# A change to a kernel

A Trainium2 kernel in Tile. Each change is traced through the code before it is run; then its result is given, and at the end why.

## The inputs

The reference program's inputs, by name, type and shape:

~~~text
L0_attn_x: float32 [16, 256, 128]
L0_attn_W_qkv: float32 [128, 384]
L0_attn_ln_gamma: float32 [8]
L0_attn_ln_beta: float32 [8]
L0_attn_W_proj: float32 [128, 128]
L0_attn_b_proj: float32 [128]
L0_ffn_Wqkv: float32 [6, 128, 3072]
L0_ffn_q_scale: float32 [6, 64]
L0_ffn_k_scale: float32 [6, 64]
L0_ffn_Wo: float32 [6, 1024, 128]
L0_ffn_ln_g: float32 [6, 128]
L0_ffn_ln_b: float32 [6, 128]
L0_ffn_W1: float32 [6, 128, 682]
L0_ffn_b1: float32 [6, 682]
L0_ffn_W2: float32 [6, 341, 128]
L0_ffn_b2: float32 [6, 128]
~~~

## The kernel

This version passes the check below.

~~~python
from contextlib import ExitStack
import numpy as np
import concourse.bass as bass
import concourse.tile as tile
from concourse import mybir
from concourse.masks import make_identity
from concourse._compat import with_exitstack
F32 = mybir.dt.float32
FR = mybir.dt.float32r
HP = mybir.dt.float16
BF = mybir.dt.bfloat16
AF = mybir.ActivationFunctionType
ALU = mybir.AluOpType
AX = mybir.AxisListType
PSUM = bass.MemoryType.PSUM
DEPTH = 6
LAYERS = 6
WB = 2
NV = 4
NSUM = 8
LAG_S, LAG_P, LAG_V, LAG_W = 1, 2, 3, 4
OFF_S, OFF_V, OFF_W, OFF_F = 1.1, 0.16, 0.9, 0.0
LOAD_AT = 9
LASTG = 1
TAIL = True
SPLIT = (2, 3, 2, 1)
SPLIT0 = (2, 2, 2, 1, 1)
USE = dict(p=0, t=1, v=1, s=2, w=3, f=3)
LQ0, LH0, LS0, LO0, LN0 = 2, 4, 6, 7, 9
F0 = (0.3, 0.3, 0.6, 0.4, 0.6, 0.3)
NB = 16
NG = 4
GB = 4
H = 16
EPS = 1e-5
CHUNKS = ((0, 128), (128, 128), (256, 85))
QPRE = 2.0
KPRE = 4.0
MASK = 1e30
VPRE = 16.0
WOPRE = 64.0
WPRE = 64.0
@with_exitstack
def kernel_body(
    ctx: ExitStack,
    tc: tile.TileContext,
    x_in,
    w0,
    g0,
    be0,
    wp0,
    bp0,
    wqkv,
    qsc,
    ksc,
    wo,
    lng,
    lnb,
    w1,
    b1,
    w2,
    b2,
    tabs,
    masks,
    out,
):
    nc = tc.nc
    V, S, G, T = nc.vector, nc.scalar, nc.gpsimd, nc.tensor
    dma = nc.sync.dma_start
    const = ctx.enter_context(tc.tile_pool(name="const", bufs=1))
    dpool = ctx.enter_context(tc.tile_pool(name="dram", bufs=1, space=bass.MemoryType.DRAM))
    ident = const.tile([128, 128], F32, name="ident")
    make_identity(nc, ident)
    onesm = const.tile([128, 128], F32, name="onesm")
    G.memset(onesm, 1.0 / 128.0)
    center = const.tile([128, 128], F32, name="center")
    V.tensor_tensor(center, ident, onesm, ALU.subtract)
    epst = const.tile([128, 1], F32, name="epst")
    G.memset(epst, EPS)
    tiny = const.tile([128, 1], F32, name="tiny")
    G.memset(tiny, 1e-36)
    xg = [const.tile([128, GB, 257], F32, name=f"xg{g}") for g in range(NG)]
    for g in range(NG):
        G.memset(xg[g][64:128, :, 0:1], 0.0)
    r1d = [dpool.tile([128, 8, 128], F32, name=f"r1d{g}") for g in range(NG)]
    wpool = ctx.enter_context(tc.tile_pool(name="wpool", bufs=1))
    w2t = wpool.tile([128, 3, 128], F32, name="w2t")
    G.memset(w2t, 0.0)
    b1t = wpool.tile([128, 2, 3], F32, name="b1t")
    G.memset(b1t, 0.0)
    w1hl = wpool.tile([128, 2, 2, 384], FR, name="w1hl")
    wohl = wpool.tile([128, 2, 8, 128], HP, name="wohl")
    b2t = wpool.tile([128, 1], F32, name="b2t")
    wq = [wpool.tile([128, 2, 512], HP, name=f"wqkv{n}") for n in range(6)]
    tqs = {}
    def load_qkv(i, n):
        raw = wpool.tile([128, 512], F32, name="wraw", bufs=2)
        dma(raw, wqkv[i][:, n * 512 : n * 512 + 512])
        S.activation(wq[n][:, 0], raw, AF.Copy, scale=WPRE)
        V.scalar_tensor_tensor(wq[n][:, 1], raw, WPRE, wq[n][:, 0], ALU.mult, ALU.subtract)
    def load_tq(i):
        tq = wpool.tile([128, 2, 2, 2, 2, 32], F32, name="tq", bufs=2)
        raw = wpool.tile([128, 512], F32, name="wraw", bufs=2)
        tab = raw.rearrange("p (s j f g d) -> p s j f g d", s=2, j=2, f=2, g=2)
        dma(tab, tabs)
        raw = wpool.tile([128, 512], F32, name="wraw", bufs=2)
        for s, src in ((0, qsc), (1, ksc)):
            rep = raw[:, s * 64 : s * 64 + 64]
            dma(rep, src[i].partition_broadcast(128))
            for pt in range(2):
                V.tensor_tensor(
                    tq[:, s, pt],
                    tab[:, s, pt],
                    rep.rearrange("p (f o d) -> p f o d", f=2, o=1).to_broadcast([128, 2, 2, 32]),
                    ALU.mult,
                )
        tqs[i] = tq
    def load_wo(i):
        for hb in range(2):
            rawf = wpool.tile([128, 4, 128], F32, name="wraw", bufs=2)
            dma(rawf, wo[i][:, hb * 4 : hb * 4 + 4])
            S.activation(wohl[:, 0, hb * 4 : hb * 4 + 4], rawf, AF.Copy, scale=WOPRE)
            V.scalar_tensor_tensor(
                wohl[:, 1, hb * 4 : hb * 4 + 4], rawf, WOPRE, wohl[:, 0, hb * 4 : hb * 4 + 4], ALU.mult, ALU.subtract
            )
    def column(dst, src):
        dma(dst, src.rearrange("(f o) -> f o", o=1))
    def load_w1(i, bank):
        gb = wpool.tile([128, 2], F32, name="gb", bufs=1)
        column(gb[:, 0:1], lng[i])
        column(gb[:, 1:2], lnb[i])
        for t in range(2):
            raw = wpool.tile([128, 512], F32, name="wraw", bufs=2)
            G.memset(raw[:, 341:384], 0.0)
            dma(raw[:, 0:341], w1[i][:, t * 341 : t * 341 + 341])
            for n, (a, k) in enumerate(CHUNKS):
                column(b1t[0:k, t, n : n + 1], b1[i][t * 341 + a : t * 341 + a + k])
            pm = bank()
            for n in range(3):
                T.matmul(
                    pm[:, n : n + 1], raw[:, n * 128 : n * 128 + 128], gb[:, 1:2], start=(n == 0), stop=(n == 2)
                )
            V.tensor_tensor(b1t[:, t], b1t[:, t], pm[:, 0:3], ALU.add)
            V.tensor_scalar(raw[:, 0:384], raw[:, 0:384], gb[:, 0:1], None, ALU.mult)
            pm = bank()
            T.matmul(pm[:, 0:384], center, raw[:, 0:384], start=True, stop=True)
            S.copy(raw[:, 0:384], pm[:, 0:384])
            V.tensor_copy(w1hl[:, 0, t], raw[:, 0:384])
            G.tensor_tensor(w1hl[:, 1, t], raw[:, 0:384], w1hl[:, 0, t].bitcast(F32), ALU.subtract)
    def load_w2(i):
        for n, (a, k) in enumerate(CHUNKS):
            dma(w2t[0:k, n], w2[i][a : a + k])
        column(b2t, b2[i])
    S.preload_act_table_set("natural_log_exp_and_others")
    def merge(parts):
        todo = []
        for off, n, gen in parts:
            for c in range(n):
                todo.append(((c + off) / n, len(todo), gen))
        for _, _, gen in sorted(todo, key=lambda e: e[:2]):
            next(gen, None)
    def first_attention(p1, p2, p3, pqp, psp0, pop, pyp, ptp=None):
        ptp = ptp or pyp
        def rsqrt(dst, src, scale):
            if dst.shape[1] != 128:
                S.activation(dst, src, AF.Ln, bias=epst, scale=scale)
                S.activation(dst, dst, AF.Exp, scale=-0.5)
                return
            n = dst.shape[1]
            a = p3.tile([128, n], F32, name=f"rqa{n}")
            b = p3.tile([128, n], F32, name=f"rqb{n}")
            V.tensor_scalar(b, src, scale, EPS, ALU.mult, ALU.add)
            S.activation(a, b, AF.Ln)
            S.activation(a, a, AF.Exp, scale=-0.5)
            V.tensor_tensor(b, b, a, ALU.mult)
            V.tensor_tensor(b, b, a, ALU.mult)
            V.tensor_scalar(b, b, -0.5, 1.5, ALU.mult, ALU.add)
            V.tensor_tensor(dst, b, a, ALU.mult)
        def row_stats(xt, pre):
            mu = p3.tile([128, 4], F32, name=f"{pre}mu")
            rs = p3.tile([128, 4], F32, name=f"{pre}rs")
            sq = p3.tile([128, 128], F32, name="sq0")
            for t in range(4):
                S.activation(sq, xt[:, t], AF.Copy, scale=-1.0 / 128.0, accum_out=mu[:, t : t + 1])
            for t in range(4):
                S.activation(sq, xt[:, t], AF.Square, bias=mu[:, t : t + 1], accum_out=rs[:, t : t + 1])
            rsqrt(rs, rs, 1.0 / 128.0)
            return mu, rs
        U = {}
        class Unit:
            pass
        def load_x(u):
            e = U[u] = Unit()
            e.xt = p3.tile([128, 4, 128], F32, name="xt", bufs=5)
            dma(e.xt, x_in[2 * u : 2 * u + 2].rearrange("b (j t) c -> t (b j) c", j=2))
        w0r = p1.tile([128, 384], F32, name="w0r", bufs=1)
        load_x(0)
        dma(w0r, w0)
        wp = p3.tile([128, 2, 128], F32, name="wp", bufs=1)
        for c in range(2):
            dma(wp[c * 64 : c * 64 + 64], wp0)
        gam = p1.tile([128, 8], F32, name="gam", bufs=1)
        bet = p1.tile([128, 8], F32, name="bet", bufs=1)
        bpt = p3.tile([128, 128], F32, name="bpt", bufs=1)
        dma(gam, g0.partition_broadcast(128))
        dma(bet, be0.partition_broadcast(128))
        dma(bpt, bp0.partition_broadcast(128))
        pm = pqp.tile([128, 512], F32, name="pq")
        T.matmul(pm[:, 0:384], onesm, w0r, start=True, stop=True)
        V.tensor_tensor(w0r, w0r, pm[:, 0:384], ALU.subtract)
        w3 = w0r[:, 0:256].rearrange("p (h d) -> p h d", d=8)
        wm = p1.tile([128, 32], F32, name="wm", bufs=1)
        V.tensor_reduce(wm, w3, AX.X, ALU.add)
        V.tensor_scalar(wm, wm, 0.125, None, ALU.mult)
        V.tensor_tensor(w3, w3, wm.unsqueeze(2).to_broadcast([128, 32, 8]), ALU.subtract)
        w0hl = p1.tile([128, 2, 384], FR, name="w0hl", bufs=1)
        V.tensor_copy(w0hl[:, 0], w0r)
        V.tensor_tensor(w0hl[:, 1], w0r, w0hl[:, 0].bitcast(F32), ALU.subtract)
        NV0 = 12
        v0 = [p3.tile([128, 2, 8, 18], HP, name=f"v0_{t}", bufs=1) for t in range(NV0)]
        for t in range(NV0):
            G.memset(v0[t][:, 0, :, 16:18], 1.0)
            G.memset(v0[t][:, 1, :, 16:18], 0.0)
        def stage_load(u):
            if u:
                load_x(u)
            e = U[u]
            _, e.rs = row_stats(e.xt, "a")
            e.rv = p1.tile([128, 4], F32, name="rv")
            V.tensor_scalar(e.rv, e.rs, VPRE, None, ALU.mult)
            yield
            e.xnt = p1.tile([128, 2, 4, 128], FR, name="xnt")
            pt = ptp.tile([128, 4, 128], F32, name="pt" if ptp is not pyp else "py")
            for t in range(4):
                T.transpose(pt[:, t], e.xt[:, t], ident)
            S.copy(e.xnt[:, 0], pt)
            V.tensor_tensor(e.xnt[:, 1], pt, e.xnt[:, 0].bitcast(F32), ALU.subtract)
            G.tensor_tensor(e.xt, e.xt, bpt.unsqueeze(1).to_broadcast([128, 4, 128]), ALU.add)
            yield
        def stage_qkv(u):
            e = U[u]
            e.qk = p1.tile([128, 4, 256], F32, name="qk")
            for t in range(4):
                pq = pqp.tile([128, 512], F32, name="pq")
                for n, (a, b) in enumerate(((0, 0), (0, 1), (1, 0))):
                    T.matmul(pq[:, 0:384], e.xnt[:, a, t], w0hl[:, b], start=(n == 0), stop=(n == 2))
                S.activation(e.qk[:, t], pq[:, 0:256], AF.Copy, scale=e.rs[:, t : t + 1])
                v = v0[(4 * u + t) % NV0]
                pv = pq[:, 256:384].rearrange("p (m e) -> p m e", m=8)
                rv = e.rv[:, t : t + 1]
                S.activation(v[:, 0, :, 0:16], pv, AF.Copy, scale=rv)
                V.scalar_tensor_tensor(v[:, 1, :, 0:16], pv, rv, v[:, 0, :, 0:16], ALU.mult, ALU.subtract)
                yield
            qk3 = e.qk.rearrange("p t (h d) -> p (t h) d", d=8)
            sq = p1.tile([128, 128, 8], F32, name="sqk")
            S.activation(sq, qk3, AF.Square)
            sm = p1.tile([128, 128], F32, name="sm")
            V.tensor_reduce(sm, sq, AX.X, ALU.add)
            rsqrt(sm, sm, 0.125)
            V.tensor_tensor(qk3, qk3, sm.unsqueeze(2).to_broadcast([128, 128, 8]), ALU.mult)
            G.tensor_tensor(qk3, qk3, gam.unsqueeze(1).to_broadcast([128, 128, 8]), ALU.mult)
            G.tensor_tensor(qk3, qk3, bet.unsqueeze(1).to_broadcast([128, 128, 8]), ALU.add)
            yield
        def stage_heads(u):
            e = U[u]
            e.hl = []
            for s in range(2):
                src = e.qk[:, :, s * 128 : s * 128 + 128].rearrange("p t (h d) -> p t h d", d=8)
                hl = p1.tile([128, 4, 16, 4, 8], HP, name=f"hl{s}")
                for t in range(4):
                    hi, lo = hl[:, t, :, 0], hl[:, t, :, 2 if s else 1]
                    S.copy(hi, src[:, t])
                    G.tensor_tensor(lo, src[:, t], hi, ALU.subtract)
                    if s:
                        V.tensor_copy(hl[:, t, :, 1:4:2], hl[:, t, :, 0:3:2])
                    else:
                        V.tensor_copy(hl[:, t, :, 2:4], hl[:, t, :, 0:2])
                tr = p2.tile([128, 4, 4, 128], HP, name=f"tr{s}")
                nc.sync.dma_start_transpose(
                    tr.rearrange("p t i q -> p (t i) q"), hl.rearrange("p t h a d -> p (t h a d)")
                )
                e.hl.append(tr)
                yield
        def stage_soft(u, n2):
            e = U[u]
            p0 = p2.tile([128, 2, 8, 128], F32, name="p0")
            for n in range(2):
                t = 2 * n2 + n
                for jj in range(2):
                    ps = psp0.tile([128, 4, 2, 64], F32, name="ps")
                    for i in range(4):
                        for c in range(2):
                            cols = slice(64 * c, 64 * c + 64)
                            for vp in range(2):
                                r = slice(64 * jj + 32 * vp, 64 * jj + 32 * vp + 32)
                                T.matmul(
                                    ps[64 * vp : 64 * vp + 64, i, c],
                                    e.hl[0][r, t, i, cols],
                                    e.hl[1][r, t, i, cols],
                                    start=True,
                                    stop=True,
                                )
                    nm = p2.tile([128, 8], F32, name="nm0", bufs=4)
                    psf = ps.rearrange("p i c k -> p (i c) k")
                    V.tensor_reduce(nm, psf, AX.X, ALU.max)
                    V.tensor_tensor(
                        p0[:, n, 4 * jj : 4 * jj + 4].rearrange("p i (c k) -> p (i c) k", c=2),
                        psf,
                        nm.unsqueeze(2).to_broadcast([128, 8, 64]),
                        ALU.subtract,
                    )
                    yield
            e.pt = {}
            for n in range(2):
                pf = p0[:, n]
                S.activation(pf, pf, AF.Exp)
                ph = p2.tile([128, 2, 8, 128], HP, name="ph")
                S.copy(ph[:, 0], pf)
                G.tensor_tensor(ph[:, 1], pf, ph[:, 0], ALU.subtract)
                e.pt[n] = p3.tile([128, 16, 128], HP, name="pt0", bufs=3)
                nc.sync.dma_start_transpose(e.pt[n], ph.rearrange("p l m k -> p (l m k)"))
                yield
        def stage_out(u, n2):
            e = U[u]
            for n in range(2):
                t = 2 * n2 + n
                pt0 = e.pt[n]
                v = v0[(4 * u + t) % NV0]
                o0 = p3.tile([128, 2, 8, 8], F32, name="o0")
                for c in range(2):
                    r = slice(64 * c, 64 * c + 64)
                    po = pop.tile([128, 8, 18], F32, name="po")
                    for gm in range(8):
                        p = gm % 4 * 2 + gm // 4
                        for q, (a, b) in enumerate(((0, 0), (0, 1), (1, 0))):
                            T.matmul(po[:, p], pt0[r, a * 8 + gm], v[r, b, p], start=(q == 0), stop=(q == 2))
                    rc = p3.tile([128, 8], F32, name="rc0")
                    V.reciprocal(rc, po[:, :, 16])
                    for hp in range(2):
                        h = slice(64 * hp, 64 * hp + 64)
                        V.tensor_tensor(
                            o0[h, c],
                            po[h, :, hp * 8 : hp * 8 + 8],
                            rc[h].unsqueeze(2).to_broadcast([64, 8, 8]),
                            ALU.mult,
                        )
                yield
                py = pyp.tile([128, 512], F32, name="py")
                T.transpose(py[:, 0:128], o0.rearrange("p c a b -> p (c a b)"), ident)
                ot0 = p3.tile([128, 128], F32, name="ot0")
                S.copy(ot0, py[:, 0:128])
                py = pyp.tile([128, 512], F32, name="py")
                for c in range(2):
                    r = slice(64 * c, 64 * c + 64)
                    for hp in range(2):
                        T.matmul(
                            py[r, 0:128],
                            ot0[r, hp * 64 : hp * 64 + 64],
                            wp[r, hp],
                            start=(hp == 0),
                            stop=(hp == 1),
                        )
                V.scalar_tensor_tensor(e.xt[:, t], py[:, 0:128], 1.0 / VPRE, e.xt[:, t], ALU.mult, ALU.add)
                yield
        def stage_norm(u):
            e = U[u]
            g, hb = divmod(u, 2)
            dma(r1d[g][:, 4 * hb : 4 * hb + 4], e.xt)
            mu, rs = row_stats(e.xt, "b")
            xn = p3.tile([128, 4, 128], F32, name="xn")
            V.tensor_tensor(mu, mu, rs, ALU.mult)
            for t in range(4):
                S.activation(xn[:, t], e.xt[:, t], AF.Identity, bias=mu[:, t : t + 1], scale=rs[:, t : t + 1])
            yield
            pt = ptp.tile([128, 4, 128], F32, name="pt" if ptp is not pyp else "py")
            for t in range(4):
                T.transpose(pt[:, t], xn[:, t], ident)
            pb = pt.rearrange("p (b j) t -> p b (j t)", j=2)
            S.copy(xg[g][0:64, 2 * hb : 2 * hb + 2, 0:256], pb[0:64])
            S.copy(xg[g][64:128, 2 * hb : 2 * hb + 2, 1:257], pb[64:128])
            yield
        NU = 8
        for k in range(2 * NU + LN0):
            parts = []
            for lag, step, off, n, stage in (
                (0, 2, F0[0], 2, stage_load),
                (LH0, 2, F0[1], 2, stage_heads),
                (LQ0, 2, F0[2], 5, stage_qkv),
                (LS0, 1, F0[3], 6, stage_soft),
                (LO0, 1, F0[4], 4, stage_out),
                (LN0, 2, F0[5], 2, stage_norm),
            ):
                m, n2 = divmod(k - lag, 2)
                if 0 <= m < NU and (step == 1 or n2 == 0):
                    parts.append((off, n, stage(m, n2) if step == 1 else stage(m)))
            merge(parts)
            if LAYERS and LOAD_AT < k < LOAD_AT + 7:
                load_qkv(0, k - LOAD_AT - 1)
            if LAYERS and k == LOAD_AT + 7:
                load_tq(0)
                load_wo(0)
                load_w1(0, lambda: pqp.tile([128, 512], F32, name="pq"))
                load_w2(0)
    def layernorm_half(sq, dst, src, bank):
        pm = bank()
        n = src.shape[1]
        T.matmul(pm.rearrange("p (b t) -> p b t", b=n), center, src, start=True, stop=True)
        S.activation(sq, pm, AF.Square)
        pm = bank()
        T.matmul(pm, onesm, sq, start=True, stop=True)
        S.activation(sq, pm, AF.Ln, bias=epst)
        S.activation(sq, sq, AF.Exp, scale=-0.5)
        V.tensor_tensor(
            dst.rearrange("p (b t) -> p b t", b=n), src, sq.rearrange("p (b t) -> p b t", b=n), ALU.mult
        )
    with ExitStack() as st:
        fas = [st.enter_context(tc.tile_pool(name=f"fa{n}", bufs=2)) for n in range(3)]
        fps = [
            st.enter_context(tc.tile_pool(name=f"fp{n}", bufs=k, space=PSUM)) for n, k in enumerate(SPLIT0)
        ]
        first_attention(*fas, *fps)
    banks = [ctx.enter_context(tc.tile_pool(name=f"bank{n}", bufs=k, space=PSUM)) for n, k in enumerate(SPLIT)]
    def bank(kind):
        n = USE[kind]
        return banks[n].tile([128, 512], F32, name=f"bank{n}")
    front = ctx.enter_context(tc.tile_pool(name="front", bufs=WB))
    keep = ctx.enter_context(tc.tile_pool(name="keep", bufs=1))
    work = ctx.enter_context(tc.tile_pool(name="work", bufs=WB))
    identr = keep.tile([128, 128], FR, name="identr")
    V.tensor_copy(identr, ident)
    identb = keep.tile([128, 128], BF, name="identb")
    V.tensor_copy(identb, ident)
    maskf = keep.tile([128, 2, 64], F32, name="maskf")
    dma(maskf, masks)
    maskb = keep.tile([128, 2, 64], BF, name="maskb")
    V.tensor_copy(maskb, maskf)
    vbs = [keep.tile([128, 2, 8, 65], F32, name=f"vb{n}") for n in range(NV)]
    for n in range(NV):
        G.memset(vbs[n][:, :, :, 64:65], WPRE / VPRE)
    vw0 = [keep.tile([128, 8, 65], F32, name=f"vw0_{n}") for n in range(4)]
    for n in (0, 2):
        G.memset(vw0[n], 0.0)
    tiles = {}
    total = LAYERS * 32
    class Tl:
        pass
    def stage_x(t):
        i, r = divmod(t, 32)
        g, r = divmod(r, 8)
        b, j = divmod(r, 2)
        d = tiles[t] = Tl()
        d.t, d.i, d.g, d.b, d.j = t, i, g, b, j
        if j == 0:
            xhl = front.tile([128, 2, 2, 4, 32], HP, name="xhl", bufs=2)
            xb = xg[g][:, b, 0:256].rearrange("p (j w t) -> p j w t", j=2, w=4)[:, :, ::-1]
            S.copy(xhl[:, 0], xb)
            G.tensor_tensor(xhl[:, 1], xb, xhl[:, 0], ALU.subtract)
            d.xhl = xhl.rearrange("p a j s t -> p a j (s t)")
        else:
            d.xhl = tiles[t - 1].xhl
    turns = []
    def turn(k):
        for f in turns[:k]:
            f()
        del turns[:k]
    def turned(src, dst, mb):
        hold = []
        def one(m):
            if m == 0:
                hold.append(bank("t").rearrange("p (m q) -> p m q", q=128))
            tc.keep_in_program_order(T.transpose(hold[0][:, m], src[:, m], ident))
            if m == 3:
                S.copy(dst[:, mb * 4 : mb * 4 + 4], hold[0])
        turns.extend((lambda m=m: one(m)) for m in range(4))
    def project(d, n):
        pp = bank("p")
        for q, (a, c) in enumerate(((0, 0), (0, 1), (1, 0))):
            mm = T.matmul(pp, d.xhl[:, a, d.j], wq[n][:, c], start=(q == 0), stop=(q == 2))
            if q:
                tc.keep_in_program_order(mm)
            turn(2 if q == 1 else 1)
        if d.t % 32 == 31 and d.i + 1 < LAYERS:
            load_qkv(d.i + 1, n)
        return pp
    def stage_p(t):
        d = tiles[t]
        tq = tqs[d.i]
        d.nat = {}
        for s in (1, 0):
            r = front.tile([128, 16], F32, name="r", bufs=3)
            mcs = []
            for hb in range(2):
                pp = project(d, 2 * s + hb)
                p4 = pp.rearrange("p (h f d) -> p h f d", f=2, d=32)
                prod = front.tile([128, 8, 2, 2, 32], F32, name="mc", bufs=2)
                V.tensor_tensor(
                    prod,
                    p4.unsqueeze(3).to_broadcast([128, 8, 2, 2, 32]),
                    tq[:, s, d.j].unsqueeze(1).to_broadcast([128, 8, 2, 2, 32]),
                    ALU.mult,
                )
                mc = front.tile([128, 8, 64], F32, name="sum", bufs=NSUM)
                m2 = prod.rearrange("p h f g d -> p h f (g d)")
                sq = front.tile([128, 8, 64], F32, name="sq")
                S.activation(sq, pp.rearrange("p (h d) -> p h d", d=64), AF.Square)
                V.tensor_reduce(r[:, hb * 8 : hb * 8 + 8], sq, AX.X, ALU.add)
                G.tensor_tensor(mc, m2[:, :, 0], m2[:, :, 1], ALU.add)
                mcs.append(mc)
                if hb == 0:
                    yield
            S.activation(r, r, AF.Ln, bias=tiny)
            S.activation(r, r, AF.Exp, scale=-0.5)
            G.tensor_scalar(r, r, 1e12 / WPRE, None, ALU.min)
            for hb in range(2):
                mc = mcs[hb]
                rb = r[:, hb * 8 : hb * 8 + 8]
                G.tensor_tensor(mc, mc, rb.unsqueeze(2).to_broadcast([128, 8, 64]), ALU.mult)
            d.nat[s] = mcs
            yield
        d.vb = vb = vbs[t % NV]
        for hb in range(2):
            pp = project(d, 4 + hb)
            S.copy(
                vb[:, :, hb * 4 : hb * 4 + 4, 0:64],
                pp.rearrange("p (m a d) -> p a m d", a=2, d=64),
            )
            if hb == 0:
                yield
        d.v31 = work.tile([128, 8, 65], F32, name="v31", bufs=4)
        d.vw2 = work.tile([128, 8, 65], F32, name="vw2", bufs=4)
        d.vw0 = vw0[t % 4]
        dma(d.v31[64:128], vb[0:64, 1])
        dma(d.v31[0:64], vb[64:128, 0])
        for a in range(2):
            dma(d.vw2[64 * a : 64 * a + 64], vb[32:96, a])
            dma(d.vw0[64 * a : 64 * a + 32], vb[96:128, a])
            if d.j:
                dma(d.vw0[64 * a + 32 : 64 * a + 64], tiles[t - 1].vb[0:32, a])
        yield
    def line_up(t):
        if 0 <= t - LAG_S < total:
            d = tiles[t - LAG_S]
            d.kt = front.tile([128, 8, 128], F32, name="kt", bufs=4)
            d.qt = front.tile([128, 8, 128], F32, name="qt", bufs=2)
            for s, dst in ((1, d.kt), (0, d.qt)):
                for hb in range(2):
                    turned(d.nat[s][hb].rearrange("p (m a) d -> p m (a d)", a=2), dst, hb)
        if 0 <= t - LAG_P < total:
            d = tiles[t - LAG_P]
            d.pt = work.tile([128, 8, 128], F32, name="pt", bufs=2)
            for mb in range(2):
                turned(d.p[:, mb * 4 : mb * 4 + 4].rearrange("p m a k -> p m (a k)"), d.pt, mb)
    def stage_s(t):
        d = tiles[t]
        pss = []
        for a in range(2):
            ps = bank("s").rearrange("p (m k) -> p m k", k=64)
            T.matmul(
                ps,
                identb,
                maskb[:, d.j].unsqueeze(1).to_broadcast([128, 8, 64]),
                start=True,
                stop=False,
                skip_group_check=True,
            )
            pss.append(ps)
        for m in range(8):
            for s in range(4):
                for a in range(2):
                    r = slice(64 * a, 64 * a + 64)
                    q = slice(32 * s, 32 * s + 32)
                    n = 2 if s < 3 else 1
                    T.matmul(
                        pss[a][q, m, 0 : 32 * n],
                        d.qt[r, m, q],
                        d.kt[r, m, 32 * s : 32 * s + 32 * n],
                        start=False,
                        stop=False,
                        skip_group_check=True,
                    )
                if s == 3 and d.j:
                    for a in range(2):
                        r = slice(64 * a, 64 * a + 64)
                        T.matmul(
                            pss[a][q, m, 32:64],
                            d.qt[r, m, q],
                            tiles[t - 1].kt[r, m, 0:32],
                            start=False,
                            stop=False,
                            skip_group_check=True,
                        )
        nms = []
        for a in range(2):
            nm = work.tile([128, 8], FR, name="nm", bufs=4)
            V.tensor_reduce(nm, pss[a], AX.X, ALU.max, negate=True)
            nms.append(nm)
        yield
        d.p = work.tile([128, 8, 2, 64], F32, name="p", bufs=2)
        for a in range(2):
            T.matmul(
                pss[a],
                identr,
                nms[a].unsqueeze(2).to_broadcast([128, 8, 64]),
                start=False,
                stop=True,
                skip_group_check=True,
            )
            S.activation(d.p[:, :, a], pss[a], AF.Exp)
        yield
    def drain():
        for _ in range(6):
            turn(4)
            yield
    def stage_v(t):
        d = tiles[t]
        ohl = work.tile([128, 2, 8, 2, 64], HP, name="ohl", bufs=2)
        vv = {
            (0, 0): d.vb[:, 0],
            (2, 1): d.vb[:, 1],
            (0, 1): d.v31,
            (2, 0): d.v31,
            (1, 0): d.vw2,
            (1, 1): d.vw2,
            (3, 0): d.vw0,
            (3, 1): d.vw0,
        }
        for mb in range(2):
            po = [bank("v")[:, 0:260].rearrange("p (m d) -> p m d", d=65) for a in range(2)]
            for m in range(4):
                for s in range(4):
                    for a in range(2):
                        r = slice(64 * a, 64 * a + 64)
                        q = slice(32 * s, 32 * s + 32)
                        mm = mb * 4 + m
                        T.matmul(po[a][q, m], d.pt[r, mm, q], vv[s, a][r, mm], start=True, stop=True)
            of = work.tile([128, 4, 2, 64], F32, name="of", bufs=2)
            for a in range(2):
                rc = work.tile([128, 4], F32, name="rc", bufs=4)
                V.reciprocal(rc, po[a][:, :, 64])
                V.tensor_tensor(
                    of[:, :, a], po[a][:, :, 0:64], rc.unsqueeze(2).to_broadcast([128, 4, 64]), ALU.mult
                )
            h = slice(mb * 4, mb * 4 + 4)
            S.copy(ohl[:, 0, h], of)
            G.tensor_tensor(ohl[:, 1, h], of, ohl[:, 0, h], ALU.subtract)
            if mb:
                d.ot = work.tile([128, 2, 8, 128], HP, name="ot", bufs=2)
                nc.sync.dma_start_transpose(
                    d.ot.rearrange("p l m q -> p (l m) q"), ohl.rearrange("p l m a d -> p (l m a d)")
                )
            yield
    def stage_w(t):
        d = tiles[t]
        py = bank("w")
        n = 0
        for m in range(8):
            for l, e in ((0, 0), (0, 1), (1, 0)):
                T.matmul(py[:, 0:128], wohl[:, e, m], d.ot[:, l, m], start=(n == 0), stop=(n == 23))
                n += 1
        yv = py[:, 0:128].rearrange("p (s t) -> p s t", t=32)
        for a in range(2):
            r = slice(64 * a, 64 * a + 64)
            c0 = 128 * d.j + a
            xv = xg[d.g][r, d.b, c0 : c0 + 128].rearrange("p (w t) -> p w t", t=32)[:, ::-1]
            V.scalar_tensor_tensor(xv, yv[r], 1.0 / (VPRE * WOPRE), xv, ALU.mult, ALU.add)
        if t % 32 == 31 and d.i + 1 < LAYERS:
            load_wo(d.i + 1)
        yield
    def emit_out(b, nb):
        g, k = divmod(b, GB)
        n = 2 * nb
        pool, name, bufs = (front, "sum", NSUM) if b >= NB - 2 else (work, "of", 2)
        r1 = pool.tile([128, 4, 128], F32, name=name, bufs=bufs)[:, 0:n]
        dma(r1, r1d[g][:, 2 * k : 2 * k + n])
        pool, name, bufs = (front, "sum", NSUM) if b >= NB - 2 else (work, "gt", 1)
        yt = pool.tile([128, 12 if name == "gt" else 4, 128], F32, name=name, bufs=bufs)[:, 0:n]
        for a in range(2):
            r = slice(64 * a, 64 * a + 64)
            pm = bank("p")[:, 0:256].rearrange("p (t c) -> p t c", c=64)[:, 0:n]
            for t in range(n):
                c0 = t % 2 * 128 + a
                T.transpose(pm[:, t], xg[g][r, k + t // 2, c0 : c0 + 128], ident[r, r])
            V.tensor_tensor(yt[:, :, r], pm, r1[:, :, r], ALU.add)
        dma(out[b : b + nb].rearrange("b (j t) c -> t (b j) c", j=2), yt)
    def stage_f(i, b, nb):
        last = i == LAYERS - 1
        final = b + nb == NB
        w = 256 * nb
        turn = []
        def psum():
            kind = "f"
            if last and b == NB - 1:
                turn.append(0)
                kind = "tvf"[len(turn) % 3]
            elif last and b >= NB - 2 * LASTG:
                kind = "p"
            return bank(kind)[:, 0:w]
        g, k = divmod(b, GB)
        if last and b == NB - 1:
            xhl = front.tile([128, 2, 512], FR, name="mc", bufs=2)[:, :, 0:w]
            xf = front.tile([128, 512], F32, name="sum", bufs=NSUM)[:, 0:w]
        else:
            xhl = work.tile([128, 2, 512], FR, name="xnhl", bufs=1)[:, :, 0:w]
            xf = None
        gt = work.tile([128, 3, 512], F32, name="gt", bufs=1)[:, :, 0:w]
        if xf is None:
            xf = gt[:, 1]
        layernorm_half(gt[:, 0], xf, xg[g][:, k : k + nb, 0:256], psum)
        S.copy(xhl[:, 0], xf)
        V.tensor_tensor(xhl[:, 1], xf, xhl[:, 0].bitcast(F32), ALU.subtract)
        yield
        def proj(t, n):
            pm = psum()
            for q, (a, c) in enumerate(((0, 0), (0, 1), (1, 0))):
                T.matmul(pm, w1hl[:, c, t, n * 128 : n * 128 + 128], xhl[:, a], start=(q == 0), stop=(q == 2))
            return pm
        for n in range(3):
            pm = proj(1, n)
            S.activation(gt[:, n], pm, AF.Identity, bias=b1t[:, 1, n : n + 1])
            if n < 2:
                yield
        gi = S.activation(gt, gt, AF.Gelu)
        if not (last and final):
            with tc.issue_after(gi.ins), tc.high_priority():
                S.preload_act_table_set("natural_log_exp_and_others")
        yield
        for n in range(3):
            pm = proj(0, n)
            V.scalar_tensor_tensor(gt[:, n], pm, b1t[:, 0, n : n + 1], gt[:, n], ALU.add, ALU.mult)
            if n < 2:
                yield
        if final and not last:
            load_w1(i + 1, lambda: bank("f"))
        yield
        pm = psum()
        for n in range(3):
            T.matmul(pm, w2t[:, n], gt[:, n], start=(n == 0), stop=(n == 2))
        yv = pm.rearrange("p (b t) -> p b t", b=nb)
        for a in range(2):
            r = slice(64 * a, 64 * a + 64)
            xv = xg[g][r, k : k + nb, a : a + 256]
            V.scalar_tensor_tensor(xv, yv[r], b2t[r], xv, ALU.add, ALU.add)
        if final and not last:
            load_w2(i + 1)
        if last:
            emit_out(b, nb)
        yield
    ffn = None
    for t in range(total + LAG_W + 8 if LAYERS else 0):
        if t == 0:
            stage_x(0)
        if t + 1 < total:
            if (t + 1) % 32 == 0:
                load_tq((t + 1) // 32)
            stage_x(t + 1)
        line_up(t)
        parts = []
        if t >= total:
            parts.append((0.0, 6, drain()))
        for lag, off, n, stage in (
            (0, 0.0, 6, stage_p),
            (LAG_S, OFF_S, 2, stage_s),
            (LAG_V, OFF_V, 2, stage_v),
            (LAG_W, OFF_W, 1, stage_w),
        ):
            if 0 <= t - lag < total:
                parts.append((off, n, stage(t - lag)))
        f = t - LAG_W - 4
        if TAIL and f == total - 6:
            parts.append((OFF_F, 8, stage_f(LAYERS - 1, NB - 2, 1)))
        if TAIL and f == total - 4:
            ffn = stage_f(LAYERS - 1, NB - 1, 1)
        elif 0 <= f < total and f % 4 == 0:
            ffn = stage_f(f // 32, f // 4 % 8 * 2, 2)
        if ffn:
            parts.append((OFF_F, 2, ffn))
        merge(parts)
    if not LAYERS:
        for hg in range(2 * NG):
            emit_out(2 * hg, 2)
def _constants():
    f = np.float32
    half = np.arange(0, 64, 2, dtype=f)
    inv_freq = (f(1.0) / np.power(f(10000.0), (half / f(64)).astype(f))).astype(f)
    t = np.arange(256, dtype=f)
    ang = (t[:, None] * inv_freq[None, :]).astype(f)
    cos = np.cos(ang.astype(np.float64))
    sin = np.sin(ang.astype(np.float64))
    base = ((half + f(0.4 * 64)) / f(1.4 * 64)).astype(f).astype(np.float64)
    power = ((t - 128) / 16).astype(np.float64)
    scale = base[None, :] ** power[:, None]
    tabs = np.zeros((128, 2, 2, 2, 2, 32), f)
    order = np.concatenate([np.arange(32 * w, 32 * w + 32) for w in (3, 2, 1, 0)])
    for pt in range(2):
        rows = pt * 128 + order
        for s in range(2):
            m = scale[rows] * QPRE if s == 0 else KPRE / scale[rows]
            tabs[:, s, pt, 0, 0] = tabs[:, s, pt, 1, 1] = cos[rows] * m
            tabs[:, s, pt, 0, 1] = sin[rows] * m
            tabs[:, s, pt, 1, 0] = -sin[rows] * m
    i = np.arange(32)[:, None]
    k = np.arange(32)[None, :]
    both = np.concatenate([k > i, k < i], 1)
    first = np.concatenate([k > i, k < 32 + 0 * i], 1)
    masks = np.stack([np.concatenate([both] * 3 + [last]) for last in (first, both)], 1)
    return {"tabs": tabs, "masks": np.where(masks, -MASK, 0.0).astype(f)}
_INS = [
    "L0_attn_x",
    "L0_attn_W_qkv",
    "L0_attn_ln_gamma",
    "L0_attn_ln_beta",
    "L0_attn_W_proj",
    "L0_attn_b_proj",
    "L0_ffn_Wqkv",
    "L0_ffn_q_scale",
    "L0_ffn_k_scale",
    "L0_ffn_Wo",
    "L0_ffn_ln_g",
    "L0_ffn_ln_b",
    "L0_ffn_W1",
    "L0_ffn_b1",
    "L0_ffn_W2",
    "L0_ffn_b2",
]
_OUTS = [((16, 256, 128), "float32")]
def kernel(**inputs):
    import concourse.bacc as _bacc
    from concourse.bass_utils import run_bass_kernel_spmd as _run
    nc = _bacc.Bacc("TRN2", target_bir_lowering=False, num_devices=1)
    arrays, args = {}, []
    def add(name, a):
        a = np.ascontiguousarray(a)
        arrays[name] = a
        args.append(nc.dram_tensor(name, a.shape, mybir.dt.from_np(a.dtype), kind="ExternalInput").ap())
    for name in _INS:
        a = np.asarray(inputs[name])
        if name == "L0_attn_W_proj":
            a = a.reshape(8, 2, 8, 128).transpose(0, 2, 1, 3).reshape(64, 2, 128)
        if name == "L0_ffn_Wo":
            a = a.reshape(DEPTH, 8, 128, 128).transpose(0, 2, 1, 3)
        add(f"in_{name}_dram", a)
    for name, a in _constants().items():
        add(f"const_{name}_dram", a)
    for i, (shape, dtype) in enumerate(_OUTS):
        dt = mybir.dt.from_np(np.dtype(dtype))
        args.append(nc.dram_tensor(f"out_{i}_dram", shape, dt, kind="ExternalOutput").ap())
    with tile.TileContext(nc, schedule_with_timeline_sim=True) as tc:
        kernel_body(tc, *args)
    r = _run(nc, [arrays], core_ids=[0])
    got = tuple(r.results[0][f"out_{i}_dram"] for i in range(len(_OUTS)))
    return got[0]
~~~

## The check

Each version is built for the chip and then run in the instruction-level simulator with its race detector on. The run must end, and the outputs must be finite and agree with the reference within bounds. A version can fail by a data race, a semaphore race, a deadlock, NaN or inf, wrong values, a read of memory that it has not written, or a refusal by the build. The simulator fills memory that was never written with NaN and refuses most reads of bytes that still belong to an earlier tile. Tile gives a tile its slot at its first write; tiles of one tag take their slots in the order in which the code first writes them, while other ready work may be reordered; a deadlock over slots is found when the kernel is built.

## Change 1, to the kernel above

~~~diff
--- before.py
+++ after.py
@@ -18,8 +18,9 @@
 WB = 2
 NV = 4
 NSUM = 8
-LAG_S, LAG_P, LAG_V, LAG_W = 1, 2, 3, 4
-OFF_S, OFF_V, OFF_W, OFF_F = 1.1, 0.16, 0.9, 0.0
+LAG_S, LAG_P, LAG_V, LAG_W = 1, 2, 3, 5
+AT_P = tuple(c / 6 for c in range(6))
+AT_E, AT_V, AT_W, AT_S, AT_F = (0.05, 0.21), (0.1, 0.43), (0.26,), (0.72,), (0.23, 0.55, 0.9)
 LOAD_AT = 9
 LASTG = 1
 TAIL = True
@@ -40,6 +41,8 @@
 VPRE = 16.0
 WOPRE = 64.0
 WPRE = 64.0
+W1PRE = 32.0
+W1PRE = 32.0
 @with_exitstack
 def kernel_body(
     ctx: ExitStack,
@@ -88,7 +91,7 @@
     G.memset(w2t, 0.0)
     b1t = wpool.tile([128, 2, 3], F32, name="b1t")
     G.memset(b1t, 0.0)
-    w1hl = wpool.tile([128, 2, 2, 384], FR, name="w1hl")
+    w1hl = wpool.tile([128, 2, 2, 384], HP, name="w1hl")
     wohl = wpool.tile([128, 2, 8, 128], HP, name="wohl")
     b2t = wpool.tile([128, 1], F32, name="b2t")
     wq = [wpool.tile([128, 2, 512], HP, name=f"wqkv{n}") for n in range(6)]
@@ -141,15 +144,20 @@
                     pm[:, n : n + 1], raw[:, n * 128 : n * 128 + 128], gb[:, 1:2], start=(n == 0), stop=(n == 2)
                 )
             V.tensor_tensor(b1t[:, t], b1t[:, t], pm[:, 0:3], ALU.add)
+            if t == 0:
+                V.tensor_scalar(b1t[:, 0], b1t[:, 0], W1PRE, None, ALU.mult)
             V.tensor_scalar(raw[:, 0:384], raw[:, 0:384], gb[:, 0:1], None, ALU.mult)
             pm = bank()
             T.matmul(pm[:, 0:384], center, raw[:, 0:384], start=True, stop=True)
             S.copy(raw[:, 0:384], pm[:, 0:384])
-            V.tensor_copy(w1hl[:, 0, t], raw[:, 0:384])
-            G.tensor_tensor(w1hl[:, 1, t], raw[:, 0:384], w1hl[:, 0, t].bitcast(F32), ALU.subtract)
+            S.activation(w1hl[:, 0, t], raw[:, 0:384], AF.Copy, scale=W1PRE)
+            V.scalar_tensor_tensor(
+                w1hl[:, 1, t], raw[:, 0:384], W1PRE, w1hl[:, 0, t], ALU.mult, ALU.subtract
+            )
     def load_w2(i):
         for n, (a, k) in enumerate(CHUNKS):
             dma(w2t[0:k, n], w2[i][a : a + k])
+        V.tensor_scalar(w2t, w2t, 1.0 / W1PRE, None, ALU.mult)
         column(b2t, b2[i])
     S.preload_act_table_set("natural_log_exp_and_others")
     def merge(parts):
@@ -159,6 +167,24 @@
                 todo.append(((c + off) / n, len(todo), gen))
         for _, _, gen in sorted(todo, key=lambda e: e[:2]):
             next(gen, None)
+    def merge_at(parts):
+        todo = [(at, k, gen) for k, (places, gen) in enumerate(parts) for at in places]
+        for _, _, gen in sorted(todo, key=lambda e: e[:2]):
+            next(gen, None)
+    last_pe = []
+    def pin(made):
+        if last_pe:
+            tc.add_manual_dep(
+                made.ins,
+                last_pe[0].name,
+                mybir.DependencyInfo(mybir.DependencyClass.NoSync, mybir.DependencyReason.DATA),
+                reason="pin",
+            )
+        last_pe[:] = [made.ins]
+    def mul(*args, **how):
+        pin(T.matmul(*args, **how))
+    def flip(*args):
+        pin(T.transpose(*args))
     def first_attention(p1, p2, p3, pqp, psp0, pop, pyp, ptp=None):
         ptp = ptp or pyp
         def rsqrt(dst, src, scale):
@@ -401,18 +427,6 @@
                 load_wo(0)
                 load_w1(0, lambda: pqp.tile([128, 512], F32, name="pq"))
                 load_w2(0)
-    def layernorm_half(sq, dst, src, bank):
-        pm = bank()
-        n = src.shape[1]
-        T.matmul(pm.rearrange("p (b t) -> p b t", b=n), center, src, start=True, stop=True)
-        S.activation(sq, pm, AF.Square)
-        pm = bank()
-        T.matmul(pm, onesm, sq, start=True, stop=True)
-        S.activation(sq, pm, AF.Ln, bias=epst)
-        S.activation(sq, sq, AF.Exp, scale=-0.5)
-        V.tensor_tensor(
-            dst.rearrange("p (b t) -> p b t", b=n), src, sq.rearrange("p (b t) -> p b t", b=n), ALU.mult
-        )
     with ExitStack() as st:
         fas = [st.enter_context(tc.tile_pool(name=f"fa{n}", bufs=2)) for n in range(3)]
         fps = [
@@ -468,16 +482,14 @@
         def one(m):
             if m == 0:
                 hold.append(bank("t").rearrange("p (m q) -> p m q", q=128))
-            tc.keep_in_program_order(T.transpose(hold[0][:, m], src[:, m], ident))
+            flip(hold[0][:, m], src(m), ident)
             if m == 3:
                 S.copy(dst[:, mb * 4 : mb * 4 + 4], hold[0])
         turns.extend((lambda m=m: one(m)) for m in range(4))
     def project(d, n):
         pp = bank("p")
         for q, (a, c) in enumerate(((0, 0), (0, 1), (1, 0))):
-            mm = T.matmul(pp, d.xhl[:, a, d.j], wq[n][:, c], start=(q == 0), stop=(q == 2))
-            if q:
-                tc.keep_in_program_order(mm)
+            mul(pp, d.xhl[:, a, d.j], wq[n][:, c], start=(q == 0), stop=(q == 2))
             turn(2 if q == 1 else 1)
         if d.t % 32 == 31 and d.i + 1 < LAYERS:
             load_qkv(d.i + 1, n)
@@ -544,18 +556,19 @@
             d.qt = front.tile([128, 8, 128], F32, name="qt", bufs=2)
             for s, dst in ((1, d.kt), (0, d.qt)):
                 for hb in range(2):
-                    turned(d.nat[s][hb].rearrange("p (m a) d -> p m (a d)", a=2), dst, hb)
+                    nat = d.nat[s][hb].rearrange("p (m a) d -> p m (a d)", a=2)
+                    turned(lambda m, nat=nat: nat[:, m], dst, hb)
         if 0 <= t - LAG_P < total:
             d = tiles[t - LAG_P]
             d.pt = work.tile([128, 8, 128], F32, name="pt", bufs=2)
             for mb in range(2):
-                turned(d.p[:, mb * 4 : mb * 4 + 4].rearrange("p m a k -> p m (a k)"), d.pt, mb)
+                turned(lambda m, mb=mb: d.p[:, mb * 4 + m].rearrange("p a k -> p (a k)"), d.pt, mb)
     def stage_s(t):
         d = tiles[t]
         pss = []
         for a in range(2):
             ps = bank("s").rearrange("p (m k) -> p m k", k=64)
-            T.matmul(
+            mul(
                 ps,
                 identb,
                 maskb[:, d.j].unsqueeze(1).to_broadcast([128, 8, 64]),
@@ -570,7 +583,7 @@
                     r = slice(64 * a, 64 * a + 64)
                     q = slice(32 * s, 32 * s + 32)
                     n = 2 if s < 3 else 1
-                    T.matmul(
+                    mul(
                         pss[a][q, m, 0 : 32 * n],
                         d.qt[r, m, q],
                         d.kt[r, m, 32 * s : 32 * s + 32 * n],
@@ -581,7 +594,7 @@
                 if s == 3 and d.j:
                     for a in range(2):
                         r = slice(64 * a, 64 * a + 64)
-                        T.matmul(
+                        mul(
                             pss[a][q, m, 32:64],
                             d.qt[r, m, q],
                             tiles[t - 1].kt[r, m, 0:32],
@@ -594,10 +607,14 @@
             nm = work.tile([128, 8], FR, name="nm", bufs=4)
             V.tensor_reduce(nm, pss[a], AX.X, ALU.max, negate=True)
             nms.append(nm)
-        yield
+        d.scores = pss, nms
+        yield
+    def stage_e(t):
+        d = tiles[t]
+        pss, nms = d.scores
         d.p = work.tile([128, 8, 2, 64], F32, name="p", bufs=2)
         for a in range(2):
-            T.matmul(
+            mul(
                 pss[a],
                 identr,
                 nms[a].unsqueeze(2).to_broadcast([128, 8, 64]),
@@ -606,10 +623,11 @@
                 skip_group_check=True,
             )
             S.activation(d.p[:, :, a], pss[a], AF.Exp)
-        yield
+            yield
     def drain():
-        for _ in range(6):
-            turn(4)
+        for c in range(6):
+            if len(turns) > 4 * (5 - c):
+                turn(4)
             yield
     def stage_v(t):
         d = tiles[t]
@@ -632,7 +650,7 @@
                         r = slice(64 * a, 64 * a + 64)
                         q = slice(32 * s, 32 * s + 32)
                         mm = mb * 4 + m
-                        T.matmul(po[a][q, m], d.pt[r, mm, q], vv[s, a][r, mm], start=True, stop=True)
+                        mul(po[a][q, m], d.pt[r, mm, q], vv[s, a][r, mm], start=True, stop=True)
             of = work.tile([128, 4, 2, 64], F32, name="of", bufs=2)
             for a in range(2):
                 rc = work.tile([128, 4], F32, name="rc", bufs=4)
@@ -655,7 +673,7 @@
         n = 0
         for m in range(8):
             for l, e in ((0, 0), (0, 1), (1, 0)):
-                T.matmul(py[:, 0:128], wohl[:, e, m], d.ot[:, l, m], start=(n == 0), stop=(n == 23))
+                mul(py[:, 0:128], wohl[:, e, m], d.ot[:, l, m], start=(n == 0), stop=(n == 23))
                 n += 1
         yv = py[:, 0:128].rearrange("p (s t) -> p s t", t=32)
         for a in range(2):
@@ -679,7 +697,7 @@
             pm = bank("p")[:, 0:256].rearrange("p (t c) -> p t c", c=64)[:, 0:n]
             for t in range(n):
                 c0 = t % 2 * 128 + a
-                T.transpose(pm[:, t], xg[g][r, k + t // 2, c0 : c0 + 128], ident[r, r])
+                flip(pm[:, t], xg[g][r, k + t // 2, c0 : c0 + 128], ident[r, r])
             V.tensor_tensor(yt[:, :, r], pm, r1[:, :, r], ALU.add)
         dma(out[b : b + nb].rearrange("b (j t) c -> t (b j) c", j=2), yt)
     def stage_f(i, b, nb):
@@ -697,32 +715,45 @@
             return bank(kind)[:, 0:w]
         g, k = divmod(b, GB)
         if last and b == NB - 1:
-            xhl = front.tile([128, 2, 512], FR, name="mc", bufs=2)[:, :, 0:w]
+            xhl = front.tile([128, 2, 2, 512], HP, name="mc", bufs=2)[:, :, 0, 0:w]
             xf = front.tile([128, 512], F32, name="sum", bufs=NSUM)[:, 0:w]
         else:
-            xhl = work.tile([128, 2, 512], FR, name="xnhl", bufs=1)[:, :, 0:w]
+            xhl = work.tile([128, 2, 512], HP, name="xnhl", bufs=1)[:, :, 0:w]
             xf = None
         gt = work.tile([128, 3, 512], F32, name="gt", bufs=1)[:, :, 0:w]
         if xf is None:
             xf = gt[:, 1]
-        layernorm_half(gt[:, 0], xf, xg[g][:, k : k + nb, 0:256], psum)
+        src, sq = xg[g][:, k : k + nb, 0:256], gt[:, 0]
+        pm = psum()
+        mul(pm.rearrange("p (b t) -> p b t", b=nb), center, src, start=True, stop=True)
+        S.activation(sq, pm, AF.Square)
+        yield
+        pm = psum()
+        mul(pm, onesm, sq, start=True, stop=True)
+        S.activation(sq, pm, AF.Ln, bias=epst)
+        S.activation(sq, sq, AF.Exp, scale=-0.5)
+        V.tensor_tensor(
+            xf.rearrange("p (b t) -> p b t", b=nb), src, sq.rearrange("p (b t) -> p b t", b=nb), ALU.mult
+        )
         S.copy(xhl[:, 0], xf)
-        V.tensor_tensor(xhl[:, 1], xf, xhl[:, 0].bitcast(F32), ALU.subtract)
+        V.tensor_tensor(xhl[:, 1], xf, xhl[:, 0], ALU.subtract)
+        yield
         yield
         def proj(t, n):
             pm = psum()
             for q, (a, c) in enumerate(((0, 0), (0, 1), (1, 0))):
-                T.matmul(pm, w1hl[:, c, t, n * 128 : n * 128 + 128], xhl[:, a], start=(q == 0), stop=(q == 2))
+                mul(pm, w1hl[:, c, t, n * 128 : n * 128 + 128], xhl[:, a], start=(q == 0), stop=(q == 2))
             return pm
         for n in range(3):
             pm = proj(1, n)
-            S.activation(gt[:, n], pm, AF.Identity, bias=b1t[:, 1, n : n + 1])
+            S.activation(gt[:, n], pm, AF.Identity, bias=b1t[:, 1, n : n + 1], scale=1.0 / W1PRE)
             if n < 2:
                 yield
         gi = S.activation(gt, gt, AF.Gelu)
         if not (last and final):
             with tc.issue_after(gi.ins), tc.high_priority():
                 S.preload_act_table_set("natural_log_exp_and_others")
+        yield
         yield
         for n in range(3):
             pm = proj(0, n)
@@ -734,7 +765,7 @@
         yield
         pm = psum()
         for n in range(3):
-            T.matmul(pm, w2t[:, n], gt[:, n], start=(n == 0), stop=(n == 2))
+            mul(pm, w2t[:, n], gt[:, n], start=(n == 0), stop=(n == 2))
         yv = pm.rearrange("p (b t) -> p b t", b=nb)
         for a in range(2):
             r = slice(64 * a, 64 * a + 64)
@@ -756,25 +787,26 @@
         line_up(t)
         parts = []
         if t >= total:
-            parts.append((0.0, 6, drain()))
-        for lag, off, n, stage in (
-            (0, 0.0, 6, stage_p),
-            (LAG_S, OFF_S, 2, stage_s),
-            (LAG_V, OFF_V, 2, stage_v),
-            (LAG_W, OFF_W, 1, stage_w),
+            parts.append((AT_P, drain()))
+        for lag, places, stage in (
+            (0, AT_P, stage_p),
+            (LAG_P, AT_E, stage_e),
+            (LAG_V, AT_V, stage_v),
+            (LAG_W, AT_W, stage_w),
+            (LAG_S, AT_S, stage_s),
         ):
             if 0 <= t - lag < total:
-                parts.append((off, n, stage(t - lag)))
+                parts.append((places, stage(t - lag)))
         f = t - LAG_W - 4
         if TAIL and f == total - 6:
-            parts.append((OFF_F, 8, stage_f(LAYERS - 1, NB - 2, 1)))
+            parts.append(([c / 12 for c in range(12)], stage_f(LAYERS - 1, NB - 2, 1)))
         if TAIL and f == total - 4:
             ffn = stage_f(LAYERS - 1, NB - 1, 1)
         elif 0 <= f < total and f % 4 == 0:
             ffn = stage_f(f // 32, f // 4 % 8 * 2, 2)
         if ffn:
-            parts.append((OFF_F, 2, ffn))
-        merge(parts)
+            parts.append((AT_F, ffn))
+        merge_at(parts)
     if not LAYERS:
         for hg in range(2 * NG):
             emit_out(2 * hg, 2)
~~~

### Trace

1. Hunks in order.
   - Constants: `LAG_W` 4→5, and new `AT_*` placement tuples.
   - `W1PRE` is defined twice with the same value.
   - `w1hl` becomes HP; `load_w1` scales b1 half 0 and w1 by 32; `load_w2` divides w2t by 32.
   - `merge_at` is added, with `pin`/`mul`/`flip`, which chain PE instructions.
   - `layernorm_half` is removed and inlined in `stage_f`.
   - `turned` takes a callable.
   - `stage_s` is split, with the exponent moving to `stage_e` at `LAG_P`=2.
   - `drain` takes turns conditionally.
   - `stage_v`, `stage_w`, `emit_out` and `stage_f` use the pinned calls.
   - `xhl` becomes HP (tags xnhl, mc), and `stage_f` gets more yields.
   - The main loop uses `merge_at`; the tail is placed at c/12.

2. Scaling of w1, b1 and w2. Does the factor 32 cancel? Half 1: `scale=1.0 / W1PRE` with bias `b1t[:, 1]` unscaled gives pm/32+b. Half 0: pm is 32·val, b1t[:,0] is 32·b, and the product meets w2t/32. Padding rows of w2t are zeros from the memset and stay zero. Each layer's DMA rewrites rows 0:k before the multiply, so the factor does not compound. Padded b1t columns receive pm=0 because `raw[:, 341:384]` is zeroed. The values agree.

3. fp16 operands. `S.activation(w1hl[:, 0, t], raw..., scale=W1PRE)` and the scalar_tensor_tensor residual have the same form as `load_qkv`. Both matmul operands are HP. For `b == NB - 1`, the mc tile is 2·2·512·2 = 4096 bytes, equal to prod's 1024·4 = 4096, and `[:, :, 0, 0:w]` has shape [128,2,w]. xnhl shrinks. Nothing illegal appears here.

4. Attention placement, iteration t. `line_up(t)` queues 8 kt, 8 qt and 8 pt turns, and each of six projects takes 4. The kt/qt turns end with project 3 at 0.5. `stage_s(t-1)` at 0.72 reads them afterwards. The pt turns run at 0.667 and 0.833, and `d.p` of t-2 is written by `stage_e` at 0.05 and 0.21. The callable delays reading `d.p` until then, and `d` in `line_up` last names tile t-2. Both "s" banks are taken at 0.72 and released by `stage_e` in the next iteration at 0.05/0.21, before the next 0.72. This holds together.

5. `stage_v(t-3)` at 0.1 reads pt finished at 0.833 of iteration t-1. `vbs` has 4 tiles, so tile t at 0.667 writes a tile other than t-3's. `ot` has 2 slots: tiles t-5 and t-4 occupy them, and `stage_w(t-5)` at 0.26 reads before `stage_v(t-3)` needs a slot at 0.43. No fault.

6. Bank 3 has one buffer, shared by kinds "w" and "f". Each `stage_w` finishes its py with the V reads in one segment, and each psum in `stage_f` is consumed in its own segment. PE pinning follows the same program order as the slot order, so no cycle forms there.

7. Segments of `stage_f`:
   - 1: center matmul and Square.
   - 2: onesm matmul to xhl.
   - 3: empty.
   - 4, 5, 6: proj(1, 0..2), with Gelu in 6.
   - 7: empty.
   - 8, 9, 10: proj(0, 0..2).
   - 11: w2 matmul, update and `emit_out`.

   Four iterations of three `AT_F` places give 12 calls, enough for 11 yields. A pair starting at t=f+9 comes after `stage_w` of tile f+3 in iteration f+8. Its xg update lands in iteration f+12, before `stage_x` of the next layer at f+31.

8. The tail, total=192. f = t-9.
   - f=184, at t=193, starts the pair b=12,13; it gets calls 1–3 at t=193, 4–6 at 194, 7–9 at 195 and 10–12 at 196.
   - f=186=total-6, at t=195, starts `stage_f(LAYERS - 1, NB - 2, 1)`, b=14, with all 12 calls at 0, 1/12, … 11/12.

   So b=14 begins while pair 12 still has segments 8–11 to run: 8 at 0.55 and 9 at 0.9 of t=195, then 10 and 11 at t=196.

9. Do the two generators share a slot? Both execute `gt = work.tile([128, 3, 512], F32, name="gt", bufs=1)`; only xhl and xf are diverted, and only for `b == NB - 1`. Pair 12's gt still holds the Gelu result, is written in segments 8–10, and is last read by `mul(pm, w2t[:, n], gt[:, n], ...)` in segment 11. The first write of b=14's gt is `S.activation(sq, pm, AF.Square)` with `sq = gt[:, 0]`, in segment 1 at t=195. With one slot, that Square waits for pair 12's gt to be released, so for pair 12's w2 matmul.

10. Could pair 12's PE work run ahead to release it? In the version before, the same overlap existed (pair at t=192..195, tail at 194), but its FFN matmuls were plain `T.matmul`, free to be reordered ahead. Now each goes through `pin`, which ties the new instruction to `last_pe[0]`. At t=195 the code emits b=14's `mul(pm, onesm, sq, ...)` at 1/12 = 0.083, before pair 12's segment 8 at 0.55. So the chain is:
    - pair 12's w2 matmul (t=196) follows b=14's onesm matmul through the pins;
    - the onesm matmul needs sq from Square;
    - Square needs the single gt slot;
    - the slot needs pair 12's w2 matmul.

    The ring is closed.

11. Does another line open the ring? The psum kind differs ("p" for b=14, "f" for b=12), which affects banks only. `work` has WB=2, but the tile names `bufs=1`. `tc.issue_after`/`high_priority` concern only the table preload. A NoSync edge adds no semaphore, yet it fixes the PE order, and the Trainium skill's TensorE page has matmuls start and complete in program order, so a later matmul cannot overtake the blocked one. Nothing opens it.

12. Remaining places. `drain` at t≥192: at t=192, 24 turns give 4 per call; at t=193 the 8 pt turns are taken when `8 > 4*(5-c)`, so c=4 and 5, after `stage_e` wrote p. `emit_out` for pair 12 takes another gt tile, queued behind b=14's; that adds to the same knot and makes no separate fault.

13. Weighing: the arithmetic, shapes and attention hand-offs close. The one-slot gt tag against the pinned PE order at t=195 forms a cycle that depends on no timing. The forecast is that the build finds a deadlock over slots before any value is computed. The residual doubt is whether the manual edges bind in the direction read here.

Verdict before the run: it deadlocks (chance of passing: 8 in 100).

### Result

The version deadlocked.

~~~text
DeadlockException: Deadlock detected!
Tile gt_68604 (needed by I-68607, InstActivation from kernel.py::729) is waiting for a slot of tag 'gt' (without tag= or offset=, a tile's tag is its name) of pool 'work' (bufs=1); all of that tag's slots are held by gt_68375.
If the tiles on a line above must be live at the same time, raise bufs= for their tag or give some of them another tag.
  line 879, in kernel: with tile.TileContext(nc, schedule_with_timeline_sim=True) as tc:
~~~

## Trying a fix

Steps 8 to 10 found it: gt_68604 is the tail's `gt`, whose Square at kernel.py::729 needs the one slot that gt_68375, the pair 12 tile, holds until its w2 matmul, pinned later. `xnhl`, also `bufs=1`, overlaps likewise, so starting the tail after pair 12 cures both.

~~~diff
--- before.py
+++ after.py
@@ -799,6 +799,6 @@
                 parts.append((places, stage(t - lag)))
         f = t - LAG_W - 4
-        if TAIL and f == total - 6:
-            parts.append(([c / 12 for c in range(12)], stage_f(LAYERS - 1, NB - 2, 1)))
+        if TAIL and f == total - 5:
+            parts.append(([1 + c / 12 for c in range(12)], stage_f(LAYERS - 1, NB - 2, 1)))
         if TAIL and f == total - 4:
             ffn = stage_f(LAYERS - 1, NB - 1, 1)
~~~

Pair 12 makes its w2 matmul and `emit_out` at 0.55 of t=196. The tail now starts at place 1 of that iteration, and all its segments are emitted before b=15 starts at t=197. Each holder of `gt` and `xnhl` thus ends before the next in the pinned order. No tile grows. The risk left is a fault in the b=15 tail or an fp16 error beyond the bounds, neither reached by a run yet; both look sound in the code. Chance of passing: 88 in 100.

The patched version passed the check.

The pass confirms that starting the tail one iteration later, at place 1 of t=196, removes the deadlock, and that the b=15 tail and the fp16 error hold; the patched version was not run on a chip. It cures the fault and keeps the pins. It gives up emitting b=14 among pair 12's last segments. No run tested `xnhl` alone, so its part in the deadlock is read from the code.

## Why change 1 failed

The deciding rule is that a pinned PE order must not put an instruction that a slot's release needs behind one that depends on the write waiting for that slot. It follows from `bufs=1` and `pin` in the code; the message confirms the slot wait.

The passing kernel had the overlap too: pair 12 ran over t=192 to 195, the tail from 194. Its plain `T.matmul` calls could be reordered ahead.

On a chip. The build stops while the instructions are being ordered, so no program exists and nothing reaches a chip.

The trace in hindsight. The forecast was right. Step 10 decided it, joining the `bufs=1` slot of step 9 to the pin order.

The recount agrees: f=184 gives t=193, f=186 gives t=195, eleven segments fit in twelve calls, and onesm at 0.083 precedes pair 12's segment 8 at 0.55.

The runs bear out the doubtful point of step 13: the later matmuls are held back, which the printed `add_manual_dep` call did not prove. Reordering the emission with the pins left in place was enough.

Step 12's further `gt` request, from `emit_out` for b=12, belonged to the same knot. In the patched version it is emitted at 0.55 of t=196, before b=14's gt.

To carry over. When a change chains an engine's instructions into program order, find each place where two interleaved generators share a tag with too few slots for both, here `bufs=1`. Check that every chained instruction that the release of the first one's slot needs is emitted before any chained instruction that depends on the second one's first write.
